# A change to a kernel

A Trainium2 kernel in raw Bass. Each change is traced through the code before it is run; then its result is given, and at the end why.

## The inputs

From the reference program:

~~~python
kernel_name = 'mk_metaformer_d2_conv_nhwc128_r4_13f1d5'
~~~

The reference program's inputs, by name, type and shape:

~~~text
x: float32 [1, 128, 128, 32]
L0_conv_mask: float32 [1, 128, 128]
L0_conv_ln1_w: float32 [32]
L0_conv_ln1_b: float32 [32]
L0_conv_pi_w: float32 [32, 32]
L0_conv_pi_b: float32 [32]
L0_conv_gi_w: float32 [32, 32]
L0_conv_gi_b: float32 [32]
L0_conv_ln2_w: float32 [16]
L0_conv_ln2_b: float32 [16]
L0_conv_po_w: float32 [16, 32]
L0_conv_po_b: float32 [32]
L0_conv_go_w: float32 [16, 32]
L0_conv_go_b: float32 [32]
L0_ffn_W: float32 [32, 32]
L0_ffn_V: float32 [32, 32]
L0_ffn_gamma: float32 [32]
L0_ffn_beta: float32 [32]
L1_conv_mask: float32 [1, 128, 128]
L1_conv_ln_in_w: float32 [32]
L1_conv_ln_in_b: float32 [32]
L1_conv_w_ap: float32 [32, 32]
L1_conv_b_ap: float32 [32]
L1_conv_w_ag: float32 [32, 32]
L1_conv_b_ag: float32 [32]
L1_conv_w_bp: float32 [32, 32]
L1_conv_b_bp: float32 [32]
L1_conv_w_bg: float32 [32, 32]
L1_conv_b_bg: float32 [32]
L1_conv_ln_out_w: float32 [32]
L1_conv_ln_out_b: float32 [32]
L1_conv_w_z: float32 [32, 32]
L1_conv_b_z: float32 [32]
L1_conv_w_g: float32 [32, 32]
L1_conv_b_g: float32 [32]
L1_ffn_router_w: float32 [32, 8]
L1_ffn_router_b: float32 [8]
L1_ffn_expert_w: float32 [8, 32, 32]
L1_ffn_expert_b: float32 [8, 32]
~~~

## The kernel

This version passes the check below. Parts that the changes do not touch are left out, as marked.

~~~python
from contextlib import ExitStack
import concourse.bass as bass
from concourse import mybir
ALU = mybir.AluOpType
ACT = mybir.ActivationFunctionType
AX = mybir.AxisListType
F32 = mybir.dt.float32
BF16 = mybir.dt.bfloat16
I32 = mybir.dt.int32
P = 128
C = 32
D2 = C // 2
S = P // C
TILES = P // S
GROUP = 4
GROUPS = TILES // GROUP
BANK = 512
EXPERTS = 8
CHUNK = 16
NCHUNKS = P * P // CHUNK
EPS_LN = 1e-5
# ... lines 22 to 31 left out
def build(nc, a, out):
    ctx = ExitStack()
    with ctx:
        def sb(name, shape, dt=F32):
            return ctx.enter_context(nc.sbuf_tensor(name, shape, dt))
        def sem(name):
            return ctx.enter_context(nc.semaphore(name))
        x = sb("x", [P, P, C])
        centred = sb("centred", [P, P * C])
# ... lines 41 to 51 left out
        mean = sb("mean", [P, P])
        var = sb("var", [P, P])
        sd = sb("sd", [P, P])
        rstd = sb("rstd", [P, P])
# ... lines 56 to 58 left out
        y_cm = gated_t[:, 0:C, :]
        ends = sb("ends", [P, 2 * P + 1])
        xd = gated[:, 0:C, :]
        ident = sb("ident", [P, P])
# ... lines 63 to 96 left out
        bst = sb("bst", [P, GROUPS, 6])
# ... lines 98 to 104 left out
        E8 = EXPERTS
# ... lines 106 to 111 left out
        ps = ctx.enter_context(nc.psum_tensor("ps", [P, 8 * BANK], F32))
        def bank(b, n=1):
            return ps[:, b * BANK:(b + n) * BANK]
# ... lines 115 to 117 left out
        ld_a = sem("ld_a")
# ... lines 119 to 148 left out
        s_step = [sem(f"s_step{st}") for st in range(2)]
        s_state = [sem(f"s_state{st}") for st in range(2)]
        r_step = [sem(f"r_step{st}") for st in range(2)]
        r_state = [sem(f"r_state{st}") for st in range(2)]
        ends_kept = sem("ends_kept")
        ends_again = sem("ends_again")
        flag_turned = sem("flag_turned")
        flag_set = sem("flag_set")
        y_turn = sem("y_turn")
        y_added = sem("y_added")
# ... lines 159 to 165 stand in the diff
        bn_act = sem("bn_act")
        bn_done = sem("bn_done")
        bn_var = sem("bn_var")
        block = ctx.enter_context(nc.Block())
        steps = [0]
        def chain(eng, ins):
            steps[0] += 1
            ins.then_inc(dve_step, 1)
            eng.wait_ge(dve_step, steps[0])
        class Norm:
            def __init__(self, name, chans, scale, eps):
                self.chans, self.scale, self.eps = chans, scale, eps
                self.meaned = sem(name + "_meaned")
                self.centred = sem(name + "_centred")
# ... lines 180 to 182 left out
                self.done = sem(name + "_done")
        QUARTERS = 4
        QT = P // QUARTERS
        def tok(t, q, chans):
            v = t.rearrange("p (j c) -> p j c", c=chans)
            return v[:, q * QT:(q + 1) * QT, :]
        def bcast(v, n):
            return v.unsqueeze(2).to_broadcast([P, v.shape[1], n])
        def norm_dve(dve, nm, src, ready, centre=False, meanwhile=None):
            cbuf = centred[:, 0:P * nm.chans]
            sbuf = squares[:, 0:P * nm.chans]
            def second(q):
                dve.wait_ge(nm.squared, q + 1)
                dve.tensor_reduce(var[:, q * QT:(q + 1) * QT], tok(sbuf, q, nm.chans), AX.X,
                                  ALU.add).then_inc(nm.varied, 1)
            for q in range(QUARTERS):
                ready(q)
                cols = slice(q * QT, (q + 1) * QT)
                chain(dve, dve.tensor_reduce(sums[:, cols], src(q), AX.X, ALU.add))
                ins = dve.tensor_scalar(mean[:, cols], sums[:, cols], 1.0 / nm.chans, None, ALU.mult)
                ins.then_inc(nm.meaned, 1)
                if centre:
                    dve.wait_ge(nm.meaned, q + 1)
                    dve.tensor_tensor(tok(cbuf, q, nm.chans), src(q), bcast(mean[:, cols], nm.chans),
                                      ALU.subtract).then_inc(nm.centred, 1)
                if q:
                    second(q - 1)
            second(QUARTERS - 1)
            dve.wait_ge(nm.varied, QUARTERS)
            dve.tensor_scalar(sd[:, :], var[:, :], nm.scale / nm.chans, nm.eps, ALU.mult,
                              ALU.add).then_inc(nm.varied, 1)
            if meanwhile:
                meanwhile()
            dve.wait_ge(nm.rooted, 1)
            chain(dve, dve.reciprocal(rstd2[:, :], var[:, :]))
            chain(dve, dve.tensor_tensor(newton[:, :], rstd2[:, :], rstd2[:, :], ALU.mult))
            chain(dve, dve.scalar_tensor_tensor(newton[:, :], newton[:, :], -0.5, sd[:, :], ALU.mult, ALU.mult))
            dve.scalar_tensor_tensor(rstd[:, :], newton[:, :], 1.5, rstd2[:, :], ALU.add,
                                     ALU.mult).then_inc(nm.done, 1)
            dve.wait_ge(nm.done, 1)
        def norm_pool(pool, nm, src):
            cbuf = centred[:, 0:P * nm.chans]
            for q in range(QUARTERS):
                pool.wait_ge(nm.meaned, q + 1)
                pool.tensor_tensor(tok(cbuf, q, nm.chans), src(q),
                                   bcast(mean[:, q * QT:(q + 1) * QT], nm.chans),
                                   ALU.subtract).then_inc(nm.centred, 1)
        def norm_act(act, nm, meanwhile=None):
            n = QT * nm.chans
            for q in range(QUARTERS):
                act.wait_ge(nm.centred, q + 1)
                act.activation(squares[:, q * n:(q + 1) * n], centred[:, q * n:(q + 1) * n],
                               ACT.Square).then_inc(nm.squared, 1)
            if meanwhile:
                meanwhile()
            act.wait_ge(nm.varied, QUARTERS + 1)
            act.activation(var[:, :], sd[:, :], ACT.Sqrt).then_inc(nm.rooted, 1)
        def quarter(t, q):
            return t[:, q * QT:(q + 1) * QT]
        def take_mean(dve, nm, src, q, ready, centre=False):
            ready(q)
            chain(dve, dve.tensor_reduce(quarter(sums, q), src(q), AX.X, ALU.add))
            dve.tensor_scalar(quarter(mean, q), quarter(sums, q), 1.0 / nm.chans, None,
                              ALU.mult).then_inc(nm.meaned, 1)
            if centre:
                dve.wait_ge(nm.meaned, q + 1)
                dve.tensor_tensor(tok(centred[:, 0:P * nm.chans], q, nm.chans), src(q),
                                  bcast(quarter(mean, q), nm.chans), ALU.subtract).then_inc(nm.centred, 1)
        def take_var(dve, nm, q):
            dve.wait_ge(nm.squared, q + 1)
            chain(dve, dve.tensor_reduce(quarter(var, q), tok(squares[:, 0:P * nm.chans], q, nm.chans), AX.X,
                                         ALU.add))
            dve.tensor_scalar(quarter(sd, q), quarter(var, q), nm.scale / nm.chans, nm.eps, ALU.mult,
                              ALU.add).then_inc(nm.varied, 1)
        def take_rstd(dve, nm, q):
            dve.wait_ge(nm.rooted, q + 1)
            r2, nw = quarter(rstd2, q), quarter(newton, q)
# ... lines 260 to 266 stand in the diff
                    take_mean(dve, nm, src, q, ready)
            if centre:
                for q in range(QUARTERS):
                    take_mean(dve, nm, src, q, ready, True)
            m(0)
            m(1)
# ... lines 273 to 284 stand in the diff
            gate(0, 0, True)
# ... lines 286 to 293 stand in the diff
                    gate(2 * it + b - 2, b, False)
            gate(GROUPS - 2, 0, False)
            gate(GROUPS - 1, 1, False)
        def fused_pool(pool, nm, src, work, centre=False):
            def sub(q):
                if not centre and q < QUARTERS:
                    pool.wait_ge(nm.meaned, q + 1)
                    pool.tensor_tensor(tok(centred[:, 0:P * nm.chans], q, nm.chans), src(q),
                                       bcast(quarter(mean, q), nm.chans), ALU.subtract).then_inc(nm.centred, 1)
            for q in range(QUARTERS):
                sub(q)
            with pool.Fori(0, GROUPS // 2) as it:
                work(2 * it, 0, False)
                work(2 * it + 1, 1, False)
        def fused_act(act, nm, copy, gate, meanwhile=None):
            n = QT * nm.chans
            def square(q):
                if q < QUARTERS:
                    act.wait_ge(nm.centred, q + 1)
                    act.activation(squares[:, q * n:(q + 1) * n], centred[:, q * n:(q + 1) * n],
                                   ACT.Square).then_inc(nm.squared, 1)
            def root(q):
                if q < QUARTERS:
                    act.wait_ge(nm.varied, q + 1)
                    act.activation(quarter(var, q), quarter(sd, q), ACT.Sqrt).then_inc(nm.rooted, 1)
            square(0)
            if meanwhile:
                meanwhile()
# ... lines 322 to 335 left out
            for g in range(4, GROUPS):
                copy(g, g % 2, False)
                gate(g - 1, (g - 1) % 2, False)
            gate(GROUPS - 1, 1, False)
        both = dict(scale=1.0 + EPS_LN, eps=EPS_LN * EPS_C)
# ... lines 341 to 343 left out
        n_c = Norm("nc", C, **both)
        n_z = Norm("nz", C, 1.0, EPS_LN)
        n_d = Norm("nd", C, 1.0, EPS_LN)
        def x_q(q):
            return x[:, q * QT:(q + 1) * QT, :]
        def prod_q(q):
            return prod[:, :].rearrange("p (c j) -> p j c", j=P)[:, q * QT:(q + 1) * QT, :]
# ... lines 351 to 360 left out
        p_a, p_o, p_b, p_c, p_z, p_d = (Proj(n) for n in ("pa", "po", "pb", "pc", "pz", "pd"))
# ... lines 362 to 390 left out
        def nothing(g, s, early):
            pass
        def scale_group(dve, pj, width):
            ntok = 16
            def f(g, s, early):
                if not early:
                    dve.wait_ge(pj.turned, g - 1)
                src = centred[:, 0:P * width].rearrange("p (g t c) -> p g t c", t=ntok, c=width)
                r = rstd[:, :].rearrange("p (g t) -> p g t", t=ntok)
                dst = xn[:, s, :, :].rearrange("p a b -> p (a b)")[:, 0:ntok * width]
                rg = r[:, bass.ds(g, 1), :].rearrange("p a t -> p (a t)")
                dve.tensor_tensor(dst.rearrange("p (t c) -> p t c", c=width),
                                  src[:, bass.ds(g, 1), :, :].rearrange("p a t c -> p (a t) c"),
                                  bcast(rg, width), ALU.mult).then_inc(pj.scaled, 1)
            return f
        def turn_group(pe, pj, tiles=GROUP):
            def f(g, s, early):
# ... lines 408 to 410 left out
                for t in range(tiles):
                    ins = pe.transpose(bank(s)[:, t * P:(t + 1) * P], xn[:, s, t, :], ident[:, :])
                ins.then_inc(pj.turned, 1)
            return f
        def copy_group(act, pj, tiles=GROUP):
# ... lines 416 to 426 left out
        def weights_a():
            return [(lnv[:, 0:1], col(a["L0_conv_ln1_w"])),
                    (raw[0:C, 0:C], a["L0_conv_pi_w"]),
                    (raw[0:C, C:2 * C], a["L0_conv_gi_w"]),
                    (lnv[:, 1:2], col(a["L0_conv_ln1_b"])),
                    (raw[C:C + 1, 0:C], row(a["L0_conv_pi_b"])),
                    (raw[C:C + 1, C:2 * C], row(a["L0_conv_gi_b"]))]
        def weights():
# ... lines 435 to 448 left out
            w.append((raw[0:C, 264:520].rearrange("d (e c) -> d e c", e=EXPERTS),
                      a["L1_ffn_expert_w"].rearrange("e d c -> d e c")))
            w.append((raw[C:C + 1, 264:520], row(a["L1_ffn_expert_b"].rearrange("e c -> (e c)"))))
            w.append((raw[0:C, 520:552], a["L0_ffn_W"]))
            w.append((raw[0:C, 552:584], a["L0_ffn_V"]))
            w.append((raw[0:C, 584:585], col(a["L0_ffn_gamma"])))
            w.append((raw[0:C, 585:586], col(a["L0_ffn_beta"])))
# ... lines 456 to 463 stand in the diff
            sp.dma_start(mask_c[:, :], a["L1_conv_mask"][0]).then_inc(ld_mc, 16)
            for g in range(GROUPS):
                sp.wait_ge(p_d.added, 4 * (g + 1))
                sp.dma_start(out[0, :, 16 * g:16 * g + 16, :], x[:, 16 * g:16 * g + 16, :]).then_inc(stored, 16)
            sp.wait_ge(stored, 16 * GROUPS)
        def split_rows(eng, chained, lo, hi):
            c = slice(lo, hi)
            chained(eng, eng.tensor_copy(b_hi[:, c], b_full[:, c]))
            chained(eng, eng.tensor_tensor(b_rest[:, c], b_full[:, c], b_hi[:, c], ALU.subtract))
            chained(eng, eng.tensor_copy(b_mid[:, c], b_rest[:, c]))
            chained(eng, eng.tensor_tensor(b_rest2[:, c], b_rest[:, c], b_mid[:, c], ALU.subtract))
# ... lines 475 to 477 left out
        def block_diag(eng, dst, src, blk, nb, cols):
            return eng.tensor_tensor(dst, src.unsqueeze(1).to_broadcast([P, nb, cols]),
                                     blk[:, :].unsqueeze(2).to_broadcast([P, nb, cols]), ALU.mult)
        @block.gpsimd
        def _(pool):
# ... lines 483 to 487 left out
            def select(t, w, op, fill, base, mult, pattern):
                v = t[:, :].rearrange("p (a b) -> p a b", b=w) if w else t[:, :]
                return pool.affine_select(out=v, in_=v, compare_op=op, fill=fill, base=base,
                                          pattern=pattern, channel_multiplier=mult)
            pool.memset(blk4[:, :], 1.0)
            pool.memset(blk8[:, :], 1.0)
            pool.memset(ident[:, :], 0.0)
# ... lines 495 to 500 left out
            select(ident, 0, ALU.not_equal, 1.0, 0, 1, [[-1, P]])
# ... lines 502 to 504 left out
            for e in range(EXPERTS):
                pool.memset(rank[:, e:e + 1], float(EXPERTS - e))
            pool.wait_ge(ld_m, 16)
            def mask_gated(pj, msk, chans, per):
                def f(g, s, early):
                    pool.wait_ge(pj.used, per * g + per)
                    m = msk[:, :].rearrange("p (g k) -> p g k", k=16)[:, bass.ds(g, 1), :]
                    v = gated[:, 0:chans, :].rearrange("p o (g k) -> p g o k", k=16)[:, bass.ds(g, 1), :, :]
                    v = v.rearrange("p a o k -> p (a o) k")
                    pool.tensor_tensor(v, v, m.to_broadcast([P, chans, 16]), ALU.mult).then_inc(pj.masked, 1)
                return f
            fused_pool(pool, n_a, x_q, mask_gated(p_a, mask_a, C, 1))
# ... lines 517 to 520 left out
            pool.drain().then_inc(o_built, 1)
            def add_out(pj):
                def f(g, s, early):
                    pool.wait_ge(pj.used, g + 1)
                    v = x[:, :, :].rearrange("p (g t) c -> p g (t c)", t=16)[:, bass.ds(g, 1), :]
                    v = v.rearrange("p a n -> p (a n)")
                    pool.tensor_tensor(v, v, sg[:, s, :], ALU.add).then_inc(pj.added, 1)
                return f
            def mask_and_add(g, s, early):
                pool.wait_ge(p_o.used, g + 1)
                m = mask_a[:, :].rearrange("p (g t) -> p g t", t=16)[:, bass.ds(g, 1), :]
                v = sg[:, s, :].rearrange("p (t o) -> p t o", o=C)
                pool.tensor_tensor(v, v, bcast(m.rearrange("p a t -> p (a t)"), C),
                                   ALU.mult).then_inc(p_o.masked, 1)
                pool.wait_ge(p_o.masked, g + 1)
                add_out(p_o)(g, s, early)
            with pool.Fori(0, GROUPS // 2) as it:
                mask_and_add(2 * it, 0, False)
                mask_and_add(2 * it + 1, 1, False)
            block_diag(pool, w_b[:, :, :], rep_w[:, 520:552], blk4, S, C)
            block_diag(pool, v_b[:, :, :], rep_w[:, 552:584], blk4, S, C).then_inc(wv_built, 1)
            norm_pool(pool, n_b, x_q)
# ... lines 543 to 545 left out
            block_diag(pool, w_g[:, :, :], rep_w[:, 192:224], blk4, S, C)
            block_diag(pool, w_z[:, :, :], rep_w[:, 224:256], blk4, S, C)
            block_diag(pool, w_r[:, :, :], rep_w[:, 256:264], blk4, S, EXPERTS)
            then(pool, block_diag(pool, w_e[:, :, :], rep_w[:, 264:520], blk4, S, EXPERTS * C))
            pool.drain().then_inc(rest_built, 1)
# ... lines 551 to 557 stand in the diff
                mine = m[:, S - POOL_SLOTS:S, :, :]
                pool.wait_ge(weighed, u + 1)
                pool.tensor_tensor(mine[:, :, 0:n, :], mine[:, :, 0:n, :], mine[:, :, n:2 * n, :],
                                   ALU.add).then_inc(halved, 1)
                pool.wait_ge(p_d.used, u + 1)
                for lvl in range(2):
                    pool.wait_ge(halved, 3 * u + lvl + 1)
                    n //= 2
                    pool.tensor_tensor(m[:, :, 0:n, :], m[:, :, 0:n, :], m[:, :, n:2 * n, :],
                                       ALU.add).then_inc(halved, 1)
                pool.wait_ge(halved, 3 * u + 3)
                v = x[:, :, :].rearrange("p (u t) c -> p u t c", t=S)[:, bass.ds(u, 1), :, :]
                v = v.rearrange("p a t c -> p (a t) c")
                pool.tensor_tensor(v, v, m[:, :, 0, :], ALU.add).then_inc(p_d.added, 1)
            with pool.Fori(0, TILES // 2) as it:
                reduce_experts(2 * it, 0)
                reduce_experts(2 * it + 1, 1)
        def flat(t, J):
            return t[:, bass.ds(J, 1), :].rearrange("p a i -> p (a i)") if not isinstance(J, int) else t[:, J, :]
        def sweep_pe(pe, stepped, state, base):
            def summed(st, k, b):
                return bank(2 + 2 * st + b)[:, 0:P]
            def step(st, k, b):
                J = CHUNK * st + k
                pe.matmul(summed(st, k, b), w_bs[:, :], flat(x_cm, J), start=True, stop=False,
                          skip_group_check=True)
                pe.wait_ge(state[st], base + k)
                pe.matmul(summed(st, k, b), v_t[:, :], flat(y_cm, J - 1), start=False, stop=True,
                          skip_group_check=True).then_inc(stepped[st], 1)
            pe.matmul(summed(0, 0, 0), w_bs[:, :], x_cm[:, 0, :], start=True, stop=False,
                      skip_group_check=True)
            pe.matmul(summed(0, 0, 0), v_next[:, :], ends[:, 1:P + 1], start=False, stop=False,
                      skip_group_check=True)
            pe.matmul(summed(0, 0, 0), v_wrap[:, :], ends[:, 0:P], start=False, stop=True,
                      skip_group_check=True).then_inc(stepped[0], 1)
            pe.matmul(summed(1, 0, 0), w_bs[:, :], x_cm[:, CHUNK, :], start=True, stop=False,
# ... lines 594 to 605 stand in the diff
                    act.wait_ge(stepped[st], base + k + 1)
                    act.activation(y_cm[:, CHUNK * st + k, :], bank(2 + 2 * st + k % 2)[:, 0:P],
                                   ACT.Sigmoid, bias=bn[:, 9:10]).then_inc(state[st], 1)
# ... lines 609 to 614 stand in the diff
                ins = pe.matmul(dst, lhs, src, start=True, stop=True, skip_group_check=True)
                if signal:
                    ins.then_inc(signal, 1)
            pe.wait_ge(consts, 1)
# ... lines 619 to 658 left out
            pe.wait_ge(p_a.masked, GROUPS)
            for q in range(4):
                for t in range(4):
                    ins = pe.transpose(bank(q)[:, t * P:(t + 1) * P], gated[:, 4 * q + t, :], ident[:, :])
# ... lines 663 to 688 left out
            pe.transpose(bank(6)[:, 0:P], w_b[:, :, :].rearrange("p s c -> p (s c)"), ident[:, :])
            pe.transpose(bank(6)[:, P:2 * P], v_b[:, :, :].rearrange("p s c -> p (s c)"),
                         ident[:, :]).then_inc(wv_turned, 1)
            pe.wait_ge(wv_kept, 1)
            def wx(g, s, early):
# ... lines 694 to 696 left out
                v = x_cm.rearrange("p (g t) i -> p g (t i)", t=GROUP)[:, bass.ds(g, 1), :]
# ... lines 698 to 704 left out
            pe.wait_ge(bn_dve, 3)
            pe.matmul(bank(4)[:, 0:P], w_b[:, :, :].rearrange("p s c -> p (s c)"), diag[:, :],
                      start=True, stop=True).then_inc(bn_pe, 1)
            pe.wait_ge(bn_dve, 4)
# ... lines 709 to 729 stand in the diff
                bias_into(bank(6 + s), "G")
                for t in range(GROUP):
                    ins = pe.matmul(bank(6 + s)[:, t * P:(t + 1) * P], xt[:, s, t, :],
                                    w_g[:, :, :].rearrange("p s c -> p (s c)"), start=False,
                                    stop=(t == 3), skip_group_check=True)
                ins.then_inc(gate_ready, 1)
                for h in range(2):
                    if not (early and s == 0):
                        pe.wait_ge(p_c.used, 2 * g + h - 1)
# ... lines 739 to 745 left out
            groups(pe, turn_group(pe, p_c), project_c)
            pe.wait_ge(p_c.masked, GROUPS)
# ... lines 748 to 757 left out
            for q in range(8):
# ... lines 759 to 761 left out
                for t in range(4):
                    pe.transpose(bank(q % 2)[:, t * P:(t + 1) * P], gated[:, 4 * q + t, :], ident[:, :])
                for t in range(4):
                    ins = pe.transpose(bank(2 + q % 2)[:, t * P:(t + 1) * P], gated[:, C + 4 * q + t, :],
                                       ident[:, :])
# ... lines 767 to 770 left out
            def project_z(g, s, early):
# ... lines 772 to 775 left out
                for t in range(GROUP):
# ... lines 777 to 779 left out
                ins.then_inc(p_z.projected, 1)
            groups(pe, turn_group(pe, p_z), project_z)
            pe.wait_ge(p_z.used, GROUPS)
            for b in range(2):
# ... lines 784 to 794 stand in the diff
                    ins.then_inc(d_logits, 1)
            turn = turn_group(pe, p_d)
            for g in range(GROUPS):
                turn(g, g % 2, g < 2)
                if g:
                    router(g - 1)
            router(GROUPS - 1)
            for u in range(TILES):
# ... lines 803 to 805 left out
                for h in range(2):
                    b = bank(4 + 2 * s + h)
                    bias_into(b, "E")
                    ins = pe.matmul(b, xd[:, u, :],
                                    w_e[:, :, :].rearrange("p s n -> p (s n)")[:, h * BANK:(h + 1) * BANK],
                                    start=False, stop=True, skip_group_check=True)
# ... lines 812 to 818 stand in the diff
                    act.wait_ge(pj.projected, g + 1)
                    if not early:
                        act.wait_ge(gates_free[pj], g - 1)
                    v = bank(2 + 2 * s, 2).rearrange("p (t h n) -> p t h n", h=2, n=nbank)[:, :, 1, :]
# ... lines 823 to 845 left out
            def copy_b(g, s, early):
                act.wait_ge(p_b.turned, g + 1)
                v = x_cm.rearrange("p (g t) i -> p g (t i)", t=GROUP)[:, bass.ds(g, 1), :]
                act.activation(v.rearrange("p a n -> p (a n)"), bank(s), ACT.Copy).then_inc(p_b.copied, 1)
            groups_straight(act, copy_b, nothing)
# ... lines 851 to 853 left out
            sweep_act(act, s_step, s_state, 0)
            act.wait_ge(ends_kept, 1)
            sweep_act(act, s_step, s_state, CHUNK)
            act.wait_ge(flag_set, 1)
            again = act.value_load(flag_i[0:1, 0:1], min_val=0, max_val=1)
            with act.If(again > 0):
# ... lines 860 to 866 stand in the diff
                    act.wait_ge(halves, 2 * g - 2)
                act.activation(xt[:, s, :, :].rearrange("p a b -> p (a b)"), bank(s),
                               ACT.Copy).then_inc(p_c.copied, 1)
            def gates_c(g, s, early):
                act.wait_ge(gate_ready, g + 1)
                v = out_gate[:, :, :].rearrange("p (g t) c -> p g (t c)", t=16)[:, bass.ds(g, 1), :]
                act.activation(v.rearrange("p a n -> p (a n)"), bank(6 + s), ACT.Sigmoid)\
                   .then_inc(gate_kept, 1)
                for h in range(2):
                    act.wait_ge(halves, 2 * g + h + 1)
                    if not (early and s == 0):
                        act.wait_ge(p_c.used, 2 * g + h - 1)
                    v = bank(2 + 2 * h, 2).rearrange("p (t h n) -> p t h n", h=2, n=2 * P)[:, :, 0, :]
                    act.activation(sg[:, h, :].rearrange("p (t n) -> p t n", n=2 * P), v,
                                   ACT.Sigmoid).then_inc(p_c.gates, 1)
            fused_act(act, n_c, copy_c, gates_c)
# ... lines 883 to 893 left out
            fused_act(act, n_z, copy_group(act, p_z), nothing)
            def copy_d(g, s, early):
                act.wait_ge(p_d.turned, g + 1)
                v = xd.rearrange("p (g t) i -> p g (t i)", t=GROUP)[:, bass.ds(g, 1), :]
                act.activation(v.rearrange("p a n -> p (a n)"), bank(s), ACT.Copy).then_inc(p_d.copied, 1)
            fused_act(act, n_d, copy_d, nothing)
            for q in range(QUARTERS):
                act.wait_ge(chosen, STEPS * q + 2)
                act.activation(pr[:, q * QT:(q + 1) * QT, :], lg[:, q * QT:(q + 1) * QT, :],
                               ACT.Exp).then_inc(d_exp, 1)
        @block.vector
        def _(dve):
# ... lines 906 to 912 left out
            chain(dve, dve.memset(lhs_b[0:D2 + 1, 3, :], 1.0))
            def ln_weights(lo, hi, n):
                dve.tensor_copy(lhs_b[0:C, n, :], lnv[:, 2 * n + 1:2 * n + 2].to_broadcast([C, P]))
                return dve.tensor_scalar(raw_s[:, lo:hi], raw[0:C, lo:hi], lnv[:, 2 * n:2 * n + 1], None,
                                         ALU.mult)
            def x_ready(q):
                dve.wait_ge(ld_x[q], 16)
                if q == 1:
                    dve.wait_ge(ld_a, 16 * len(weights_a()))
                    ln_weights(0, 64, 0).then_inc(a_scaled, 1)
            def build_a():
# ... lines 924 to 927 left out
                dve.tensor_scalar(avg4[:, :], bank(7)[:, 0:P], 1.0 / S, None, ALU.mult)
                chain(dve, dve.tensor_copy(b_full[:, 0:64], bank(6)[:, 64:128]))
                split_rows(dve, chain, 0, 64)
                dve.tensor_copy(rows_a[:, :, :, :], rows[:, 0:64].rearrange("p (h o) -> p h o", h=2)
                                .unsqueeze(2).to_broadcast([P, 2, S, C])).then_inc(a_built, 1)
            def gate_a(g, s, early):
# ... lines 934 to 937 left out
                dve.tensor_tensor(o, v, sg[:, s, :].rearrange("p (u s o) -> p u s o", u=4, s=S),
                                  ALU.mult).then_inc(p_a.used, 1)
# ... lines 940 to 952 left out
            def gate_o(g, s, early):
# ... lines 954 to 956 left out
                dve.tensor_tensor(w, v, w, ALU.mult).then_inc(p_o.used, 1)
            fused_dve(dve, n_o, lambda q: t_view[:, q * QT:(q + 1) * QT, :], lambda q: None,
                      scale_group(dve, p_o, D2), gate_o, centre=True)
            def x_added(q):
                dve.wait_ge(p_o.added, 2 * (q + 1))
            norm_dve(dve, n_b, x_q, x_added)
            def scale_b(g, s, early):
                if not early:
                    dve.wait_ge(p_b.turned, g - 1)
                src = centred[:, :].rearrange("p (s g t c) -> p g s t c", s=S, t=GROUP, c=C)
                r = rstd[:, :].rearrange("p (s g t) -> p g s t", s=S, t=GROUP)
                src = src[:, bass.ds(g, 1), :, :, :].rearrange("p a s t c -> p (a s) t c")
                r = r[:, bass.ds(g, 1), :, :].rearrange("p a s t -> p (a s) t")
                dve.tensor_tensor(xn[:, s, :, :].rearrange("p t (s c) -> p s t c", s=S), src,
                                  r.unsqueeze(3).to_broadcast([P, S, GROUP, C]), ALU.mult)\
                   .then_inc(p_b.scaled, 1)
            def stats_b(g, s, early):
                dve.wait_ge(p_b.projected, g + 1)
                dve.bn_stats(bst[:, bass.ds(g, 1), :].rearrange("p a n -> p (a n)"), bank(2 + s)).then_inc(p_b.used, 1)
            groups_ahead(dve, scale_b, stats_b)
            dve.wait_ge(w_kept, 1)
            dve.wait_ge(p_b.used, GROUPS)
            dve.bn_aggr(mv[:, :], bst[:, :, :].rearrange("p g n -> p (g n)")).then_inc(bn_dve, 1)
            dve.wait_ge(bn_pe, 1)
            chain(dve, dve.tensor_copy(bn[:, 0:1], bank(4)[:, 0:1]))
            chain(dve, dve.tensor_tensor(bn[:, 1:2], mv[:, 0:1], bn[:, 0:1], ALU.subtract))
            chain(dve, dve.tensor_tensor(bn[:, 1:2], bn[:, 1:2], bn[:, 1:2], ALU.mult))
            dve.tensor_tensor(bn[:, 2:3], mv[:, 1:2], bn[:, 1:2], ALU.add).then_inc(bn_dve, 1)
            dve.wait_ge(bn_pe, 2)
            dve.tensor_scalar(bn[:, 3:4], bank(4)[:, 0:1], EPS_LN, None, ALU.add).then_inc(bn_var, 1)
            dve.wait_ge(bn_act, 1)
            chain(dve, dve.reciprocal(bn[:, 5:6], bn[:, 4:5]))
            chain(dve, dve.tensor_tensor(bn[:, 6:7], bn[:, 5:6], bn[:, 5:6], ALU.mult))
            chain(dve, dve.scalar_tensor_tensor(bn[:, 6:7], bn[:, 6:7], -0.5, bn[:, 3:4], ALU.mult, ALU.mult))
            chain(dve, dve.scalar_tensor_tensor(bn[:, 7:8], bn[:, 6:7], 1.5, bn[:, 5:6], ALU.add, ALU.mult))
            chain(dve, dve.tensor_tensor(bn[:, 8:9], bn[:, 7:8], rep_w[:, 584:585], ALU.mult))
            dve.tensor_scalar(diag[:, :], ident[:, :], bn[:, 8:9], None, ALU.mult).then_inc(bn_dve, 1)
            chain(dve, dve.tensor_tensor(bn[:, 10:11], bn[:, 0:1], bn[:, 8:9], ALU.mult))
            dve.tensor_tensor(bn[:, 9:10], rep_w[:, 585:586], bn[:, 10:11], ALU.subtract).then_inc(bn_done, 1)
            dve.wait_ge(bn_pe, 3)
            dve.tensor_copy(w_bs[:, :], bank(4)[:, 0:P]).then_inc(bn_dve, 1)
            for st in range(2):
                dve.wait_ge(s_state[st], CHUNK)
            keep_ends(dve, ends_kept)
            for st in range(2):
                dve.wait_ge(s_state[st], 2 * CHUNK)
            dve.tensor_tensor(dif[:, 0:P], y_cm[:, 2 * CHUNK - 1, :], ends[:, 1:P + 1], ALU.subtract)
            chain(dve, dve.tensor_tensor(dif[:, P:2 * P], y_cm[:, CHUNK - 1, :], ends[:, P + 1:2 * P + 1],
                                         ALU.subtract))
# ... lines 1006 to 1008 left out
            chain(dve, dve.tensor_reduce(flag[:, 0:1], bank(6)[0:1, 0:P], AX.X, ALU.max))
            chain(dve, dve.tensor_scalar(flag[:, 1:2], flag[:, 0:1], SAME, None, ALU.is_gt))
            dve.tensor_copy(flag_i[:, :], flag[:, 1:2]).then_inc(flag_set, 1)
            dve.wait_ge(flag_set, 1)
            again = dve.value_load(flag_i[0:1, 0:1], min_val=0, max_val=1)
            with dve.If(again > 0):
                keep_ends(dve, ends_again)
                with dve.Fori(1, NCHUNKS - 2) as n:
# ... lines 1017 to 1031 stand in the diff
                    v = bank(2 + 2 * h, 2).rearrange("p (u h s o) -> p u h s o", u=2, h=2, s=S)[:, :, 1, :, :]
                    o = gated[:, :, :].rearrange("p o (g k) -> p g k o", k=8)[:, bass.ds(2 * g + h, 1), :, :]
# ... lines 1034 to 1040 stand in the diff
                                bank(2 + q % 2)).then_inc(f_copy_v, 1)
            def gate_z(g, s, early):
                dve.wait_ge(p_z.projected, g + 1)
                if not early:
                    dve.wait_ge(p_z.added, g - 1)
                v = out_gate[:, :, :].rearrange("p (g t) c -> p g (t c)", t=16)[:, bass.ds(g, 1), :]
                dve.tensor_tensor(sg[:, s, :], bank(2 + s), v.rearrange("p a n -> p (a n)"),
                                  ALU.mult).then_inc(p_z.used, 1)
# ... lines 1049 to 1055 stand in the diff
                        .rearrange("p a j e -> p (a j) e")
                def small(m):
                    return red[:, m, :].rearrange("p (q j) -> p q j", q=QUARTERS)[:, bass.ds(q, 1), :]\
# ... lines 1059 to 1065 stand in the diff
                else:
                    dve.wait_ge(chosen, STEPS * q + n)
                if n == 5:
                    dve.wait_ge(d_exp, q + 1)
                if n == 0:
                    ins = dve.tensor_reduce(small(0), logits, AX.X, ALU.max)
                elif n == 1:
                    ins = dve.tensor_tensor(of(lg), logits, each(0), ALU.subtract)
                elif n == 2:
                    ins = dve.scalar_tensor_tensor(of(eq), of(lg), 0.0, ranks, ALU.is_equal, ALU.mult)
                elif n == 3:
                    ins = dve.tensor_reduce(small(1), of(eq), AX.X, ALU.max)
                elif n == 4:
                    ins = dve.tensor_tensor(of(sel1), of(eq), each(1), ALU.is_equal)
                elif n == 5:
                    ins = dve.scalar_tensor_tensor(of(lg), of(sel1), -2.0, of(pr), ALU.mult, ALU.add)
                elif n == 6:
                    ins = dve.tensor_reduce(small(2), of(lg), AX.X, ALU.max)
                elif n == 7:
                    ins = dve.tensor_tensor(of(eq), of(lg), each(2), ALU.is_equal)
                elif n == 8:
                    ins = dve.tensor_tensor(of(eq), of(eq), ranks, ALU.mult)
                elif n == 9:
                    ins = dve.tensor_reduce(small(3), of(eq), AX.X, ALU.max)
                elif n == 10:
                    ins = dve.tensor_tensor(of(sel2), of(eq), each(3), ALU.is_equal)
                elif n == 11:
                    ins = dve.tensor_scalar(small(4), small(2), 1.0, None, ALU.add)
                elif n == 12:
                    ins = dve.reciprocal(small(5), small(4))
                elif n == 13:
                    ins = dve.tensor_tensor(of(sel2), of(sel2), of(pr), ALU.mult)
                elif n == 14:
                    ins = dve.tensor_tensor(of(sel1), of(sel1), of(sel2), ALU.add)
                else:
                    ins = dve.tensor_tensor(of(wgt), of(sel1), each(5), ALU.mult)
                ins.then_inc(chosen, 1)
            def weigh(u, s, early):
                dve.wait_ge(p_d.projected, u + 1)
                if not early:
                    dve.wait_ge(p_d.added, u - 1)
                w = wgt[:, :, :].rearrange("p (u s) e -> p u (s e)", s=S)[:, bass.ds(u, 1), :]
                w = w.rearrange("p a n -> p (a n)")
                dve.tensor_tensor(mixed[:, s, :, :, :].rearrange("p s e c -> p (s e) c"),
                                  bank(4 + 2 * s, 2).rearrange("p (n c) -> p n c", c=C),
                                  w.unsqueeze(2).to_broadcast([P, S * EXPERTS, C]), ALU.mult)\
                   .then_inc(weighed, 1)
            def first_sum(u, s):
                dve.wait_ge(weighed, u + 1)
                m = mixed[:, s, 0:S - POOL_SLOTS, :, :]
                h = EXPERTS // 2
                dve.tensor_tensor(m[:, :, 0:h, :], m[:, :, 0:h, :], m[:, :, h:EXPERTS, :],
                                  ALU.add).then_inc(p_d.used, 1)
            def weigh_quarter(q, first, last):
                for v in range(TILES // QUARTERS):
                    u = TILES // QUARTERS * q + v
# ... lines 1122 to 1129 left out
            dve.wait_ge(chosen, STEPS)
            weigh_quarter(0, True, False)
            with dve.Fori(1, QUARTERS - 1) as q:
                dve.wait_ge(chosen, STEPS * q + STEPS)
                weigh_quarter(q, False, False)
            dve.wait_ge(chosen, STEPS * QUARTERS)
# ... lines 1136 to 1159 left out
~~~

## The check

Each version is built for the chip and then run in the instruction-level simulator with its race detector on. The run must end, and the outputs must be finite and agree with the reference within bounds. A version can fail by a data race, a semaphore race, a deadlock, NaN or inf, wrong values, a read of memory that it has not written, or a refusal by the build. The simulator fills memory that was never written with NaN and refuses most reads of bytes that still belong to an earlier tile. The race detector takes semaphore waits and drains, with what follows from them, as order. Queue order serves between TensorE's matmuls and transposes, except in the row-tile case below; on another engine it does not order a compute instruction's write after an earlier compute instruction's read, whatever the distance. It also counts as data races, when nothing orders them, two engines on one PSUM bank and 32-partition quadrant, reads included; two matmuls from different row tiles of one tiling mode into one bank and quadrant; and two Pool instructions in which different Q7 cores both read or both write the same 16 partitions, the cores being counted from each operand's start partition. A wait on an engine's compute instruction covers its earlier compute instructions. Most reads of SBUF or PSUM bytes last written under another tensor's name are refused, padding included.

## Change 1, to the kernel above

~~~diff
--- before.py
+++ after.py
@@ -159,7 +159,7 @@
         d_logits = sem("d_logits")
         chosen = sem("chosen")
         d_exp = sem("d_exp")
-        y_final = sem("y_final")
+        y_again = sem("y_again")
         halves = sem("halves")
         gate_ready = sem("gate_ready")
         gate_kept = sem("gate_kept")
@@ -260,7 +260,7 @@
             chain(dve, dve.reciprocal(r2, quarter(var, q)))
             chain(dve, dve.tensor_tensor(nw, r2, r2, ALU.mult))
             chain(dve, dve.scalar_tensor_tensor(nw, nw, -0.5, quarter(sd, q), ALU.mult, ALU.mult))
-            chain(dve, dve.scalar_tensor_tensor(quarter(rstd, q), nw, 1.5, r2, ALU.add, ALU.mult))
+            return dve.scalar_tensor_tensor(quarter(rstd, q), nw, 1.5, r2, ALU.add, ALU.mult)
         def fused_dve(dve, nm, src, ready, scale, gate, centre=False, meanwhile=None):
             def m(q):
                 if not centre:
@@ -273,12 +273,12 @@
             take_var(dve, nm, 0)
             if meanwhile:
                 meanwhile()
-            take_rstd(dve, nm, 0)
+            chain(dve, take_rstd(dve, nm, 0))
             scale(0, 0, True)
             scale(1, 1, True)
             take_var(dve, nm, 1)
             m(2)
-            take_rstd(dve, nm, 1)
+            chain(dve, take_rstd(dve, nm, 1))
             scale(2, 0, False)
             m(3)
             take_var(dve, nm, 2)
@@ -286,8 +286,8 @@
             scale(3, 1, False)
             take_var(dve, nm, 3)
             gate(1, 1, True)
-            take_rstd(dve, nm, 2)
-            take_rstd(dve, nm, 3)
+            chain(dve, take_rstd(dve, nm, 2))
+            chain(dve, take_rstd(dve, nm, 3))
             with dve.Fori(2, GROUPS // 2) as it:
                 for b in range(2):
                     scale(2 * it + b, b, False)
@@ -456,8 +456,14 @@
             return w
         @block.sync
         def _(sp):
-            for q in range(QUARTERS):
+            def load_x(q):
                 sp.dma_start(x_q(q), a["x"][0, :, q * QT:(q + 1) * QT, :]).then_inc(ld_x[q], 16)
+            load_x(0)
+            load_x(1)
+            for dst, src in weights_a()[3:]:
+                sp.dma_start(dst, src).then_inc(ld_a, 16)
+            load_x(2)
+            load_x(3)
             sp.dma_start(mask_a[:, :], a["L0_conv_mask"][0]).then_inc(ld_m, 16)
             for dst, src in weights():
                 sp.dma_start(dst, src).then_inc(ld_w, 16)
@@ -551,7 +557,22 @@
             pool.wait_ge(ld_mc, 16)
             fused_pool(pool, n_c, x_q, mask_gated(p_c, mask_c, 2 * C, 2))
             fused_pool(pool, n_z, prod_q, add_out(p_z))
-            fused_pool(pool, n_d, x_q, nothing)
+            def centre_d(q):
+                pool.wait_ge(n_d.meaned, q + 1)
+                pool.tensor_tensor(tok(centred[:, :], q, C), x_q(q), bcast(quarter(mean, q), C),
+                                   ALU.subtract).then_inc(n_d.centred, 1)
+            def scale_d(q):
+                pool.wait_ge(n_d.done, q + 1)
+                for b in range(2):
+                    scale_group(pool, p_d, C)(2 * q + b, b, q == 0)
+            centre_d(0)
+            centre_d(1)
+            scale_d(0)
+            centre_d(2)
+            scale_d(1)
+            centre_d(3)
+            scale_d(2)
+            scale_d(3)
             def reduce_experts(u, s):
                 m = mixed[:, s, :, :, :]
                 n = EXPERTS // 2
@@ -594,12 +615,13 @@
                       skip_group_check=True)
             pe.matmul(summed(1, 0, 0), v_t[:, :], ends[:, P + 1:2 * P + 1], start=False, stop=True,
                       skip_group_check=True).then_inc(stepped[1], 1)
-            step(0, 1, 1)
-            step(1, 1, 1)
-            with pe.Fori(1, CHUNK // 2) as it:
-                for b in range(2):
+            for k in range(1, 4):
+                for st in range(2):
+                    step(st, k, k % 2)
+            with pe.Fori(0, 2) as it:
+                for k in range(6):
                     for st in range(2):
-                        step(st, 2 * it + b, b)
+                        step(st, 6 * it + 4 + k, k % 2)
         def sweep_act(act, stepped, state, base):
             for k in range(CHUNK):
                 for st in range(2):
@@ -609,6 +631,8 @@
         def keep_ends(dve, signal):
             dve.tensor_copy(ends[:, 1:P + 1], y_cm[:, 2 * CHUNK - 1, :])
             dve.tensor_copy(ends[:, P + 1:2 * P + 1], y_cm[:, CHUNK - 1, :]).then_inc(signal, 1)
+        def logits_at(q):
+            return 0 if isinstance(q, int) and q == 0 else QUARTERS - q
         @block.tensor
         def _(pe):
             def repeat(dst, src, lhs, signal=None):
@@ -709,21 +733,29 @@
             sweep_pe(pe, s_step, s_state, 0)
             pe.wait_ge(ends_kept, 1)
             sweep_pe(pe, s_step, s_state, CHUNK)
+            def turn_y(g):
+                for t in range(GROUP):
+                    ins = pe.transpose(bank(g)[:, t * P:(t + 1) * P], y_cm[:, GROUP * g + t, :], ident[:, :])
+                return ins
+            for st in range(2):
+                pe.wait_ge(s_state[st], 2 * CHUNK)
+            for g in (0, 1, 2):
+                turn_y(g).then_inc(y_turn, 1)
             pe.wait_ge(ends_kept, 2)
             pe.transpose(bank(6)[0:1, 0:P], dmax[:, :], ident[:, :]).then_inc(flag_turned, 1)
+            for g in (3, 4, 5, 7):
+                turn_y(g).then_inc(y_turn, 1)
             pe.wait_ge(flag_set, 1)
             again = pe.value_load(flag_i[0:1, 0:1], min_val=0, max_val=1)
             with pe.If(again > 0):
                 with pe.Fori(0, NCHUNKS - 2) as n:
                     pe.wait_ge(ends_again, n + 1)
                     sweep_pe(pe, r_step, r_state, n * CHUNK)
-            pe.wait_ge(y_final, 1)
-            for g in range(GROUPS):
-                if g >= 4:
-                    pe.wait_ge(y_added, g - 3)
-                for t in range(4):
-                    ins = pe.transpose(bank(4 + g % 4)[:, t * P:(t + 1) * P], y_cm[:, 4 * g + t, :], ident[:, :])
-                ins.then_inc(y_turn, 1)
+                for st in range(2):
+                    pe.wait_ge(r_state[st], (NCHUNKS - 2) * CHUNK)
+                for g in (0, 1, 2, 3, 4, 5, 7):
+                    turn_y(g).then_inc(y_again, 1)
+            turn_y(6).then_inc(y_turn, 1)
             pe.wait_ge(rest_built, 1)
             def project_c(g, s, early):
                 pe.wait_ge(p_c.copied, g + 1)
@@ -784,11 +816,13 @@
                 bias_into(bank(2 + b), "R")
             def router(g):
                 pe.wait_ge(p_d.copied, g + 1)
+                if g == GROUPS - 2:
+                    pe.wait_ge(chosen, 2)
                 for t in range(GROUP):
                     u = GROUP * g + t
-                    b = bank(2 + u // 16)
                     n = S * EXPERTS
-                    ins = pe.matmul(b[:, (u % 16) * n:(u % 16 + 1) * n], xd[:, u, :],
+                    at = logits_at(g // 2) * QT * EXPERTS + u % (TILES // QUARTERS) * n
+                    ins = pe.matmul(bank(2, 2)[:, at:at + n], xd[:, u, :],
                                     w_r[:, :, :].rearrange("p s e -> p (s e)"), start=False, stop=True,
                                     skip_group_check=True)
                 if g % 2:
@@ -812,7 +846,7 @@
                 ins.then_inc(p_d.projected, 1)
         @block.scalar
         def _(act):
-            for dst, src in weights_a():
+            for dst, src in weights_a()[:3]:
                 act.dma_start(dst, src).then_inc(ld_a, 16)
             def gates(pj, nbank):
                 def f(g, s, early):
@@ -860,7 +894,6 @@
                 with act.Fori(0, NCHUNKS - 2) as n:
                     act.wait_ge(ends_again, n + 1)
                     sweep_act(act, r_step, r_state, n * CHUNK)
-            act.drain().then_inc(y_final, 1)
             def copy_c(g, s, early):
                 act.wait_ge(p_c.turned, g + 1)
                 if not early:
@@ -1017,15 +1050,12 @@
                     for st in range(2):
                         dve.wait_ge(r_state[st], n * CHUNK)
                     keep_ends(dve, ends_again)
-            def add_y(g, b):
-                dve.wait_ge(y_turn, g + 1)
-                v = x[:, :, :].rearrange("p (s g t) c -> p g s t c", s=S, t=GROUP)[:, bass.ds(g, 1), :, :, :]
-                v = v.rearrange("p a s t c -> p (a s) t c")
-                dve.tensor_tensor(v, v, bank(4 + b).rearrange("p (t s c) -> p s t c", t=GROUP, s=S),
-                                  ALU.add).then_inc(y_added, 1)
-            with dve.Fori(0, GROUPS // 4) as it:
-                for b in range(4):
-                    add_y(4 * it + b, b)
+                dve.wait_ge(y_again, GROUPS - 1)
+            def add_y(q):
+                dve.wait_ge(y_turn, GROUPS)
+                v = ps[:, :].rearrange("p (k s c) -> p s k c", s=S, c=C)[:, q, :, :]
+                dve.tensor_tensor(x_q(q), x_q(q), v, ALU.add).then_inc(y_added, 1)
+                dve.wait_ge(y_added, q + 1)
             def gate_c(g, s, early):
                 for h in range(2):
                     dve.wait_ge(p_c.gates, 2 * g + h + 1)
@@ -1034,7 +1064,8 @@
                     o = o.rearrange("p a (u s) o -> p (a u) s o", s=S)
                     dve.tensor_tensor(o, v, sg[:, h, :].rearrange("p (u s o) -> p u s o", u=2, s=S),
                                       ALU.mult).then_inc(p_c.used, 1)
-            fused_dve(dve, n_c, x_q, lambda q: dve.wait_ge(y_added, GROUPS), scale_group(dve, p_c, C), gate_c)
+            fused_dve(dve, n_c, x_q, lambda q: q < 2 and add_y(q), scale_group(dve, p_c, C), gate_c,
+                      meanwhile=lambda: (add_y(2), add_y(3)))
             for q in range(8):
                 dve.wait_ge(f_turn, q + 1)
                 dve.tensor_copy(gated_t[:, C + 4 * q:C + 4 * q + 4, :].rearrange("p a b -> p (a b)"),
@@ -1049,7 +1080,22 @@
             fused_dve(dve, n_z, prod_q, lambda q: dve.wait_ge(f_kept, 8), scale_group(dve, p_z, C), gate_z)
             def z_added(q):
                 dve.wait_ge(p_z.added, 2 * (q + 1))
-            fused_dve(dve, n_d, x_q, z_added, scale_group(dve, p_d, C), nothing)
+            def mean_d(q):
+                take_mean(dve, n_d, x_q, q, z_added)
+            def rstd_d(q):
+                take_rstd(dve, n_d, q).then_inc(n_d.done, 1)
+            mean_d(0)
+            mean_d(1)
+            take_var(dve, n_d, 0)
+            rstd_d(0)
+            mean_d(2)
+            take_var(dve, n_d, 1)
+            rstd_d(1)
+            mean_d(3)
+            take_var(dve, n_d, 2)
+            take_var(dve, n_d, 3)
+            rstd_d(2)
+            rstd_d(3)
             def choose(q, n):
                 def of(t):
                     return t.rearrange("p (q j) e -> p q j e", q=QUARTERS)[:, bass.ds(q, 1), :, :]\
@@ -1059,7 +1105,8 @@
                         .rearrange("p a j -> p (a j)")
                 def each(m):
                     return bcast(small(m), EXPERTS)
-                logits = of(bank(2, 2).rearrange("p (j e) -> p j e", e=EXPERTS))
+                logits = bank(2, 2).rearrange("p (q j e) -> p q j e", q=QUARTERS, e=EXPERTS)\
+                    [:, bass.ds(logits_at(q), 1), :, :].rearrange("p a j e -> p (a j) e")
                 ranks = rank[:, :].unsqueeze(1).to_broadcast([P, QT, EXPERTS])
                 if n == 0:
                     dve.wait_ge(d_logits, q + 1)
~~~

### Trace

1. Hunks in order.
 - `y_final` becomes `y_again`.
 - `take_rstd` returns its last instruction unchained; `fused_dve` chains it at all four calls.
 - `sp` loads x quarters 0 and 1, then `weights_a()[3:]`, then quarters 2 and 3.
 - Pool gets `centre_d`/`scale_d` for `n_d`: `centred`, `mean`, `rstd`, `xn`, `n_d.done`, `p_d.scaled`, `p_d.turned`.
 - `sweep_pe` is unrolled differently on banks 2..5.
 - `logits_at` permutes the router quarters.
 - PE's `turn_y` uses banks 0..7, `y_turn` and `y_again`.
 - Router placement changes, with a wait on `chosen`.
 - `act` keeps `weights_a()[:3]` and loses its drain.
 - `add_y` becomes four quarter adds, two of them in `meanwhile`.
 - DVE's `n_d` loses its scaling; `choose` reads the permuted slot.

2. Constants: S=4, TILES=32, GROUPS=8, QT=32, NCHUNKS=1024. `ld_a`: 3 DMAs from `sp` and 3 from `act` give 96, and `x_ready(1)` waits `16 * len(weights_a())` = 96. Only the full total is awaited in print, so two queues on one semaphore do no harm. Destinations and shapes are unchanged.

3. `take_rstd`: the other users get `chain(dve, take_rstd(...))`, the same stream as before. In `n_d`, the last op increments `n_d.done`, its only printed increment. Quarters of `rstd2`, `newton` and `rstd` are disjoint, so quarter 3 need not wait for quarter 2's last op.

4. `sweep_pe`: unrolled k=1,2,3, then `6 * it + 4 + k`: it=0 gives 4..9, it=1 gives 10..15. Every k from 1 to 15 occurs once, and 6*it+4 is even, so `k % 2` is the right bank parity. Does the first matmul of step k overwrite the bank that ACT still reads for k-2? Step k-1 on that stream waited `state >= base + k - 1`, which means indices 0..k-2 are done. For k=4 that is step 3's wait for base+3. Closed.

5. `turn_y` before the flag. PE waits `s_state[st] >= 32` for both streams, so all 32 rows of `y_cm` are written and ACT has finished reading banks 2..5. Banks 0 and 1 were last read by ACT in `copy_b`, before those sigmoids, so they are covered. Bank 4's DVE copy into `w_bs` precedes `ends_kept`=1, which PE awaited. Groups 0, 1, 2 go to banks 0, 1, 2. The flag transpose goes to bank 6, and groups 3, 4, 5, 7 to their own banks while DVE reads bank 6: no shared bank. `turn_y(6)` comes after `flag_set`, after DVE's read of bank 6.

6. The repeat branch. ACT rewrites `y_cm` only after `r_step` increments, which come from PE matmuls behind the early transposes; a wait on them covers those reads. After the loop PE waits `r_state >= 1022*16 = 16352`, which is what ACT's 1022 sweeps of 16 give. Seven transposes increment `y_again` to 7, and DVE awaits `GROUPS - 1` = 7 outside its `Fori`, inside its `If`. `y_turn` is 3+4+1 = 8 either way. On the repeat path the wait for 8 follows `turn_y(6)`, so the new transposes are also done.

7. `add_y` values. Old token index: s*32 + g*4 + t, from column (t s c) of group g. New: `p (k s c) -> p s k c` with k=4g+t in bank g, s=q, landing in `x_q(q)[k]` = token 32q+k. Same mapping. The read crosses eight banks in one VectorE instruction; the advanced-details page of the Trainium skill says TRN2 can read several PSUM banks in one instruction. There is one PSUM input, and the output is in SBUF.

8. Can PE write a bank while `add_y(2)` or `add_y(3)` reads all eight? After `turn_y(6)` the next PSUM work is `turn_group(pe, p_c)`; its wait is left out (lines 408-410), but the data it turns is produced by `scale(0)`, which DVE issues after `meanwhile`. Each `add_y` ends with `dve.wait_ge(y_added, q + 1)`, so `p_c.scaled` implies all four reads are over. ACT's copies await `p_c.turned`. `m(2)` and `m(3)` come after their adds; for them the lambda evaluates `False` and adds nothing. Pool reads `x_q(0)` and `x_q(1)` meanwhile, disjoint from quarters 2 and 3. No conflict.

9. Pool's `n_d`. Does Pool read its own `centred` write unordered? Pool increments `centred`, ACT squares, DVE takes the variance, ACT roots, DVE increments `done`, Pool waits `done >= q+1`: ordered. Groups 2q and 2q+1 cover 32 tokens, exactly quarter q. For `xn` slots 0 and 1 at first use: Pool's `add_out(p_z)` waited `p_z.used` 8, behind `projected` 8, behind PE's last turns. For g=2..7 it waits `turned >= g-1`. All operands start at partition 0 and lie in SBUF, so the Pool core rule holds and the operation is legal.

10. Deadlock in the interleaving? ACT's order is left out (lines 322-335), but the passing `n_c` constrains it. There `m(2)` follows `take_rstd(0)`, so `root(0)` precedes `square(2)`; that suits `centre_d(2)` behind `scale_d(0)`. Likewise `m(3)` follows `take_rstd(1)`, so `root(1)` precedes `square(3)`, suiting `centre_d(3)` behind `scale_d(1)`. Copies 0 and 1 may precede `root(1)`, and `scale_d(0)` supplies both. Copies 2 and 3 may precede `square(3)`, and `scale_d(1)` supplies both, with `turned >= 2` met by PE's `turn(1)`, ahead of `router(0)`. Copy 2 before `square(2)` also resolves, since `rstd_d(1)` needs only `squared` 2. All roots precede copy 4, and they need nothing from `scale_d(2)`. No cycle.

11. Router. Quarter offsets: q0→0, q1→768, q2→512, q3→256. Groups 0,1 write bank 2; 2..5 write bank 3; 6,7 write bank 2. DVE no longer waits for turns before `choose(0, 0)`, so it may read bank 2 early. PE is then in bank 3, and `router(6)` waits `chosen >= 2`, after steps 0 and 1, the only reads of `logits`. `choose(0, 0)` needs `d_logits` 1 from `router(1)` and nothing from router 6: no cycle. The DVE slice (q j e) = 4*32*8 = 1024 agrees with `at`. The bias is laid by the same `bias_into(..., "R")` in both banks.

12. Does `choose(1, 0)` read bank 3 while groups 4,5 write it? It waits only `d_logits` 2. Its call site is left out (lines 1122-1129). If it stands behind `weigh(0)`, `p_d.projected >= 1` covers every router; the printed lines do not settle that. `QUARTERS - q` with a loop value also relies on the builder's expressions. Whether `lg` or `eq` alias `centred` is likewise left out. No printed line makes any of these a fault.

13. Forecast: no fault follows from the printed lines. The riskiest new access is DVE's early read of bank 2 beside PE's routers, closed by `pe.wait_ge(chosen, 2)` together with the permutation. The residual risk is a race on bank 3 or on an unseen alias. A pass is expected.

Verdict before the run: it passes the check (chance of passing: 80 in 100).

### Result

The version passed the check.

## Why change 1 passed

A near version failed with a data race:

~~~text
PsumBankConflict: PSUM bank conflict (core 0): DVE READ(ps) and the earlier PE WRITE(ps) both use PSUM bank 2, partitions 0-31, and nothing orders them: the earlier instruction is PE instruction #714 and engine DVE is only synchronized with PE instructions through #710.
Prior Instruction I-1755 :  PE Matmult out=[dt.float32@ps_set+1376:[[4096, 128], [1, 32]]] in=[dt.float32@w_r_set:[[32, 128], [1, 32]], dt.float32@gated_set+1408:[[8192, 128], [1, 128]]] start_tensor_calc=False stop_tensor_calc=True tile_size=(128, 128) tile_position=(0, 0) 
[cut]
~~~

From that version to this one:

~~~diff
--- before.py
+++ after.py
@@ -632,4 +632,6 @@
             dve.tensor_copy(ends[:, 1:P + 1], y_cm[:, 2 * CHUNK - 1, :])
             dve.tensor_copy(ends[:, P + 1:2 * P + 1], y_cm[:, CHUNK - 1, :]).then_inc(signal, 1)
+        def logits_at(q):
+            return 0 if isinstance(q, int) and q == 0 else QUARTERS - q
         @block.tensor
         def _(pe):
@@ -815,9 +817,11 @@
             def router(g):
                 pe.wait_ge(p_d.copied, g + 1)
+                if g == GROUPS - 2:
+                    pe.wait_ge(chosen, 2)
                 for t in range(GROUP):
                     u = GROUP * g + t
-                    b = bank(2 + u // 16)
                     n = S * EXPERTS
-                    ins = pe.matmul(b[:, (u % 16) * n:(u % 16 + 1) * n], xd[:, u, :],
+                    at = logits_at(g // 2) * QT * EXPERTS + u % (TILES // QUARTERS) * n
+                    ins = pe.matmul(bank(2, 2)[:, at:at + n], xd[:, u, :],
                                     w_r[:, :, :].rearrange("p s e -> p (s e)"), start=False, stop=True,
                                     skip_group_check=True)
@@ -1102,5 +1106,6 @@
                 def each(m):
                     return bcast(small(m), EXPERTS)
-                logits = of(bank(2, 2).rearrange("p (j e) -> p j e", e=EXPERTS))
+                logits = bank(2, 2).rearrange("p (q j e) -> p q j e", q=QUARTERS, e=EXPERTS)\
+                    [:, bass.ds(logits_at(q), 1), :, :].rearrange("p a j e -> p (a j) e")
                 ranks = rank[:, :].unsqueeze(1).to_broadcast([P, QT, EXPERTS])
                 if n == 0:
~~~

The easiest place to break was VectorE's early read of the router logits. `choose(0, 0)` starts after `dve.wait_ge(d_logits, q + 1)`, met by `router(1)`, while PE goes on with later groups.

The rule, from the message, the stated check and the Trainium skill's PSUM page, is that two engines may not touch one bank and 32-partition quadrant unordered, even in other columns. The near version placed groups 0 to 3 in bank 2. Its message names a write at `ps_set+1376`: 1376 - 1024 = 352 = 11 * 32, so u = 11, the last matmul of `router(2)`. The DVE reader is not printed, but is likely a logits read of quarter 0.

`logits_at` now gives slots 0, 3, 2, 1. Groups 0, 1 write columns 0 to 255 of bank 2. Groups 2 to 5 write bank 3, and groups 6, 7 return to bank 2 at column 256. Before that return, `pe.wait_ge(chosen, 2)` covers `n == 0` and `n == 1`, the only steps that read `logits`. There is no cycle, since of the routers those steps need only `d_logits` 1, from `router(1)`. The reader applies the same permutation, so values match. Removing only that wait was not run.

On a chip. No chip run of this version is shown, and a pass in the simulator leaves that open.

The trace in hindsight. The forecast was right. Step 11 decided it: offsets 0, 768, 512, 256 and the wait of 2 recount correctly. Step 12 left open whether `choose(1, 0)` reads bank 3 beside groups 4 and 5, and whether `lg` or `eq` alias `centred`; the pass shows no such fault in the simulator, though the ordering lines stay unprinted. Step 10 rested on the omitted ACT order, inferred from the `n_c` use, and step 8 on the omitted wait in `turn_group`; the pass bears both out. The repeat branch of step 6 is not shown to have run.

To carry over. When a reader of PSUM results is moved ahead of the remaining matmuls, map every later write to its bank rather than its columns, check that any return to the read bank waits for the last read, and check that this wait closes no cycle.
